# Raw Bass conditioned attention and FFN kernel: revised wait on the shared query/output-projection PSUM bank

A Trainium2 kernel in raw Bass, reviewed for correctness before it was run.

## The reference

~~~python
import numpy as np
import jax
import jax.numpy as jnp
def _softmax(x, axis=-1):
    return jax.nn.softmax(x, axis=axis)
def _gelu(x):
    return jax.nn.gelu(x, approximate=True)
def _silu(x):
    return jax.nn.silu(x)
def _sigmoid(x):
    return jax.nn.sigmoid(x)
def _layernorm(x, axis=-1, eps=1e-05):
    m = jnp.mean(x, axis=axis, keepdims=True)
    v = jnp.var(x, axis=axis, keepdims=True)
    return (x - m) / jnp.sqrt(v + eps)
def _scatter_add(tgt, idx, src, axis=0):
    return tgt.at[idx].add(src)
def _segment_sum(src, seg, n):
    return jax.ops.segment_sum(src, seg, n)
kernel_name = 'mk_adaln_attn_ffn_d1_seqx_r8_b3135d'
def setup_inputs(seed: int=0):
    np.random.seed(seed)
    _w = jnp.asarray
    def _rec_inputs():
        import jax
        import jax.numpy as jnp
        _rk = jax.random.key(seed)
        x = -0.000125 + 0.9999 * jax.random.normal(jax.random.fold_in(_rk, 1), (32, 32, 256), jnp.float32)
        _lenS = 32 - jax.random.randint(jax.random.fold_in(_rk, 7), (32,), 0, max(1, 32 // 4) + 1, jnp.int32)
        _lenS2 = 32 - jax.random.randint(jax.random.fold_in(_rk, 8), (32,), 0, max(1, 32 // 4) + 1, jnp.int32)
        itok_B_0_7 = jax.random.randint(jax.random.fold_in(_rk, 11), (32,), 0, 8, jnp.int32)
        fside_8xS_0 = -0.00162727 + 0.0609077 * jax.random.normal(jax.random.fold_in(_rk, 12), (8, 32), jnp.float32)
        itok_B_1_198 = jax.random.randint(jax.random.fold_in(_rk, 13), (32,), 1, 199, jnp.int32)
        return (x, itok_B_0_7, fside_8xS_0, itok_B_1_198)
    x, itok_B_0_7, fside_8xS_0, itok_B_1_198 = _rec_inputs()
    def _L0_cond_setup():
        import jax, jax.numpy as jnp
        import numpy as np
        B, C, T = (64, 32, 256)
        D, N = (32, 8)
        key = jax.random.key(seed)
        k_x, k_s, k_w, k_b = jax.random.split(key, 4)
        scale = 1.0 / np.sqrt(C)
        x = jax.random.normal(k_x, (B, C, T), dtype=jnp.float32)
        subjects = jax.random.randint(k_s, (B,), 0, N, dtype=jnp.int64)
        weights = jax.random.normal(k_w, (N, C, D), dtype=jnp.float32) * scale
        bias = jax.random.normal(k_b, (N, D), dtype=jnp.float32) * scale
        return {'x': x, 'subjects': subjects, 'weights': weights, 'bias': bias}
    _L0_cond_all = _L0_cond_setup()
    _L0_cond_in = {k: v for k, v in _L0_cond_all.items() if k in ('weights',)}
    del _L0_cond_all
    def _L0_attn_setup():
        import jax, jax.numpy as jnp
        import numpy as np
        B, T, C = (2, 256, 256)
        H, KVH = (16, 4)
        HD = C // H
        REP = H // KVH
        def _alibi_slopes(n_head):
            start = 2.0 ** (-2.0 ** (-(np.log2(n_head) - 3.0)))
            return jnp.asarray([start ** (i + 1) for i in range(n_head)], jnp.float32)
        key = jax.random.key(seed)
        ks = jax.random.split(key, 4)
        sc = 0.02
        return {'x': jax.random.normal(ks[0], (B, T, C), jnp.float32), 'Wq': jax.random.normal(ks[1], (C, C), jnp.float32) * sc, 'Wkv': jax.random.normal(ks[2], (C, HD * KVH * 2), jnp.float32) * sc, 'Wo': jax.random.normal(ks[3], (C, C), jnp.float32) * sc, 'bo': jnp.zeros((C,), jnp.float32)}
    _L0_attn_all = _L0_attn_setup()
    _L0_attn_in = {k: v for k, v in _L0_attn_all.items() if k in ('Wq', 'Wkv', 'Wo', 'bo')}
    del _L0_attn_all
    def _L0_cond2_setup():
        import jax, jax.numpy as jnp
        import numpy as np
        B, C, T = (128, 32, 256)
        S, D = (200, 32)
        key = jax.random.key(seed)
        k1, k2, k3 = jax.random.split(key, 3)
        x = jax.random.normal(k1, (B, C, T), dtype=jnp.float32)
        conditions = jax.random.randint(k2, (B,), 0, S, dtype=jnp.int64)
        weights = jax.random.normal(k3, (S, C, D), dtype=jnp.float32) / jnp.sqrt(jnp.float32(C))
        return {'x': x, 'conditions': conditions, 'weights': weights}
    _L0_cond2_all = _L0_cond2_setup()
    _L0_cond2_in = {k: v for k, v in _L0_cond2_all.items() if k in ('weights',)}
    del _L0_cond2_all
    def _L0_ffn_setup():
        import jax, jax.numpy as jnp
        import numpy as np
        DIM_IN = 256
        DIM_HIDDEN = 1024
        key = jax.random.key(seed)
        k_x, k_g, k_u, k_d = jax.random.split(key, 4)
        s_in = 1.0 / np.sqrt(DIM_IN)
        s_hid = 1.0 / np.sqrt(DIM_HIDDEN)
        x = jax.random.normal(k_x, (4, 256, DIM_IN), dtype=jnp.float32)
        w_gate = jax.random.uniform(k_g, (DIM_HIDDEN, DIM_IN), jnp.float32, -s_in, s_in)
        w_up = jax.random.uniform(k_u, (DIM_HIDDEN, DIM_IN), jnp.float32, -s_in, s_in)
        w_down = jax.random.uniform(k_d, (DIM_IN, DIM_HIDDEN), jnp.float32, -s_hid, s_hid)
        return {'x': x, 'w_gate': w_gate, 'w_up': w_up, 'w_down': w_down}
    _L0_ffn_all = _L0_ffn_setup()
    _L0_ffn_in = {k: v for k, v in _L0_ffn_all.items() if k in ('w_gate', 'w_up', 'w_down')}
    del _L0_ffn_all
    return {'x': x, 'itok_B_0_7': itok_B_0_7, 'fside_8xS_0': fside_8xS_0, 'itok_B_1_198': itok_B_1_198, 'L0_cond_weights': _L0_cond_in['weights'], 'L0_attn_Wq': _L0_attn_in['Wq'], 'L0_attn_Wkv': _L0_attn_in['Wkv'], 'L0_attn_Wo': _L0_attn_in['Wo'], 'L0_attn_bo': _L0_attn_in['bo'], 'L0_cond2_weights': _L0_cond2_in['weights'], 'L0_ffn_w_gate': _L0_ffn_in['w_gate'], 'L0_ffn_w_up': _L0_ffn_in['w_up'], 'L0_ffn_w_down': _L0_ffn_in['w_down']}
def reference(x, itok_B_0_7, fside_8xS_0, itok_B_1_198, L0_cond_weights, L0_attn_Wq, L0_attn_Wkv, L0_attn_Wo, L0_attn_bo, L0_cond2_weights, L0_ffn_w_gate, L0_ffn_w_up, L0_ffn_w_down):
    import jax
    import jax.numpy as jnp
    def _L0_cond_ref(x, subjects, weights, bias):
        import jax, jax.numpy as jnp
        import numpy as np
        B, C, T = (64, 32, 256)
        D, N = (32, 8)
        w = weights[subjects]
        b = bias[subjects]
        out = jnp.einsum('bct,bcd->bdt', x, w)
        out = out + b[:, :, None]
        return out
    def _L0_attn_ref(x, Wq, Wkv, Wo, bo):
        import jax, jax.numpy as jnp
        import numpy as np
        B, T, C = (2, 256, 256)
        H, KVH = (16, 4)
        HD = C // H
        REP = H // KVH
        def _alibi_slopes(n_head):
            start = 2.0 ** (-2.0 ** (-(np.log2(n_head) - 3.0)))
            return jnp.asarray([start ** (i + 1) for i in range(n_head)], jnp.float32)
        Bv, Tv, Cv = x.shape
        q = (x @ Wq).reshape(Bv, Tv, H, HD).transpose(0, 2, 1, 3)
        k, v = jnp.split(x @ Wkv, 2, axis=-1)
        k = k.reshape(Bv, Tv, KVH, HD).transpose(0, 2, 1, 3)
        v = v.reshape(Bv, Tv, KVH, HD).transpose(0, 2, 1, 3)
        qg = q.reshape(Bv, REP, KVH, Tv, HD)
        scores = jnp.einsum('brgtd,bgsd->brgts', qg, k) / jnp.sqrt(jnp.float32(HD))
        idx = jnp.arange(Tv)
        diff = (idx[None, :] - idx[:, None]).astype(jnp.float32)
        slopes = _alibi_slopes(H).reshape(REP, KVH)
        bias = jnp.tril(diff)[None, None] * slopes[:, :, None, None]
        causal = idx[None, :] <= idx[:, None]
        scores = jnp.where(causal[None, None, None], scores + bias[None], -jnp.inf)
        attn = jax.nn.softmax(scores, axis=-1)
        out = jnp.einsum('brgts,bgsd->brgtd', attn, v)
        out = out.reshape(Bv, H, Tv, HD).transpose(0, 2, 1, 3).reshape(Bv, Tv, Cv)
        return out @ Wo + bo
    def _L0_cond2_ref(x, conditions, weights):
        import jax, jax.numpy as jnp
        import numpy as np
        B, C, T = (128, 32, 256)
        S, D = (200, 32)
        w = weights[conditions]
        return jnp.einsum('bct,bcd->bdt', x, w)
    def _L0_ffn_ref(x, w_gate, w_up, w_down):
        import jax, jax.numpy as jnp
        import numpy as np
        DIM_IN = 256
        DIM_HIDDEN = 1024
        gate = jnp.einsum('bsd,hd->bsh', x, w_gate)
        up = jnp.einsum('bsd,hd->bsh', x, w_up)
        gated = jax.nn.silu(gate) * up
        return jnp.einsum('bsh,dh->bsd', gated, w_down)
    x = x + _L0_attn_ref(_L0_cond_ref(x, itok_B_0_7, L0_cond_weights, fside_8xS_0), L0_attn_Wq, L0_attn_Wkv, L0_attn_Wo, L0_attn_bo)
    x = x + _L0_ffn_ref(_L0_cond2_ref(x, itok_B_1_198, L0_cond2_weights), L0_ffn_w_gate, L0_ffn_w_up, L0_ffn_w_down)
    return x
_drawn_inputs = setup_inputs
def setup_inputs(seed=0):
    import zlib
    import numpy as np
    out = dict(_drawn_inputs(seed))
    spreads = {'L0_attn_bo': (0.0, 0.1)}
    factors = {'fside_8xS_0': 8.0, 'L0_attn_Wq': 8.0}
    for name, (base, spread) in spreads.items():
        noise = np.random.default_rng([zlib.crc32(name.encode()), seed]).standard_normal(out[name].shape)
        drawn = base * np.exp(spread * noise) if base else spread * noise
        out[name] = jnp.asarray(drawn.astype(out[name].dtype))
    for name, factor in factors.items():
        out[name] = (out[name] * factor).astype(out[name].dtype)
    return out
~~~

## The kernel before

This version deadlocked:

~~~text
DeadlockException: Deadlock detected!
simulate(): machine quiescent with 36 timeline(s) still parked — deadlock:
  core 0 I-1049: parked on DeviceAcquire { device: Engine { engine: PE, component: WAIT_STAGE }, role: OTHER, parts: DeviceParts { mask: 65535, mode: 0 } }
  core 0 I-1049: parked on SemWait { wait: SyncWait { sync_type: semaphore, id: 157, ant_name: Some("q_ready"), wait_mode: sem_ge_imm, wait_value: Some(4), wait_reg: None }, receive_overhead_ns: 29 }
  core 0 I-1050: parked on DeviceAcquire { device: Engine { engine: PE, component: WAIT_STAGE }, role: OTHER, parts: DeviceParts { mask: 65535, mode: 0 } }
  core 0 I-1051: parked on DeviceAcquire { device: Engine { engine: PE, component: WAIT_STAGE }, role: OTHER, parts: DeviceParts { mask: 65535, mode: 0 } }
  core 0 I-1052: parked on DeviceAcquire { device: Engine { engine: PE, component: WAIT_STAGE }, role: OTHER, parts: DeviceParts { mask: 65535, mode: 0 } }
  core 0 I-1055: parked on DeviceAcquire { device: Engine { engine: PE, component: WAIT_STAGE }, role: OTHER, parts: DeviceParts { mask: 65535, mode: 0 } }
  core 0 I-169: parked on SemWait { wait: SyncWait { sync_type: semaphore, id: 163, ant_name: Some("ghi_ready"), wait_mode: sem_ge_imm, wait_value: Some(7), wait_reg: None }, receive_overhead_ns: 35 }
  core 0 I-171: parked on DeviceAcquire { device: Engine { engine: Pool, component: WAIT_STAGE }, role: OTHER, parts: DeviceParts { mask: 65535, mode: 0 } }
[cut]
~~~

~~~python
from contextlib import ExitStack
import numpy as np
import concourse.bass as bass
from concourse import mybir
F32 = mybir.dt.float32
F32R = mybir.dt.float32r
I32 = mybir.dt.int32
ALU = mybir.AluOpType
ACT = mybir.ActivationFunctionType
AX_X = mybir.AxisListType.X
P = 128
B, T, C = 32, 32, 256
H, KVH = 16, 4
HD = C // H
REP = H // KVH
NSUBJ, NCOND = 8, 200
HID = 1024
GB = P // T
NG = B // GB
CG = 2
NCH = NG // CG
CB = CG * GB
CT = CG * P
KT = C // P
RH = REP // 2
MT = HID // P
GRING = 4
LAG = 2
MASKED = -1.0e38
def tables():
    p = np.arange(P)
    ident = np.eye(P, dtype=np.float32)
    start = 2.0 ** (-2.0 ** (-(np.log2(H) - 3.0)))
    slopes = np.array([start ** (i + 1) for i in range(H)], np.float32)
    g, t = (p // T)[:, None, None, None], (p % T)[:, None, None, None]
    r2, j, s = np.arange(2)[:, None, None], np.arange(RH)[:, None], np.arange(T)
    slope = slopes[(2 * j + r2) * KVH + g]
    alibi = np.where(s <= t, slope * (s - t).astype(np.float32), np.float32(MASKED))
    alibi = np.broadcast_to(alibi, (P, 2, RH, T)).reshape(P, P).astype(np.float32)
    head = (((p // HD) % KVH)[:, None] == np.arange(KVH)).astype(np.float32)
    batch = ((p // T)[:, None] == np.arange(GB)).astype(np.float32)
    row = (p % T)[:, None].astype(np.float32)
    number = p[:, None].astype(np.float32)
    return np.ascontiguousarray(np.concatenate([ident, alibi, head, batch, row, number], axis=1))
NTAB = 2 * P + KVH + GB + 2
def adaln_attn_ffn(nc, x, index, subject_row, side, table, w_cond, w_cond2, w_qkv, w_o, b_o, w_ffn, out):
    ctx = ExitStack()
    with ctx:
        def sb(name, shape, dt=F32):
            return ctx.enter_context(nc.sbuf_tensor(name, shape, dt))
        def bank(name):
            return ctx.enter_context(nc.psum_tensor(name, [P, 512], F32))
        def sem(name):
            return ctx.enter_context(nc.semaphore(name))
        tab = sb("tab", [P, NTAB])
        ident = tab[:, 0:P]
        alibi = tab[:, P:2 * P]
        head_mask = tab[:, 2 * P:2 * P + KVH]
        batch_mask = tab[:, 2 * P + KVH:2 * P + KVH + GB]
        row_of_p = tab[:, 2 * P + KVH + GB:2 * P + KVH + GB + 1]
        number_of_p = tab[:, 2 * P + KVH + GB + 1:NTAB]
        idx_in = sb("idx_in", [P, 2 * NG], I32)
        idx = sb("idx", [P, 2 * NG], I32)
        subj = sb("subj", [NSUBJ, B], I32)
        side_sb = sb("side_sb", [NSUBJ, T])
        onehot = sb("onehot", [NSUBJ, B])
        side_of = sb("side_of", [NSUBJ, B, T])
        ones = sb("ones", [NSUBJ, P])
        bias_bc = sb("bias_bc", [P, B * T])
        wc1 = sb("wc1", [P, NG, T])
        wc2 = sb("wc2", [P, NG, T])
        w1bd = sb("w1bd", [P, NG, GB, T])
        w2bd = sb("w2bd", [P, NG, GB, T])
        wqkv_sb = sb("wqkv_sb", [P, KT, 2 * C])
        wo_sb = sb("wo_sb", [P, KT, C])
        bo_sb = sb("bo_sb", [P, C])
        wf = sb("wf", [P, MT, 3 * C])
        wf_hi = sb("wf_hi", [P, MT, 3 * C], F32R)
        wf_lo = sb("wf_lo", [P, MT, 3 * C], F32R)
        x_sb = sb("x_sb", [P, NG, C])
        xb = sb("xb", [P, NG, C])
        x1 = sb("x1", [P, NG, C])
        yT = sb("yT", [P, 2, KT, CT])
        qz = sb("qz", [P, 2, CB, 2, RH, T])
        kbd = sb("kbd", [P, 2, CB, KVH, T])
        vbdT = sb("vbdT", [P, 2, CB, KVH, T])
        vbd = sb("vbd", [P, 2, CB, P])
        sc = sb("sc", [P, 2, CB, P])
        mx = sb("mx", [P, 2, CB * REP])
        sm = sb("sm", [P, 2, CB * REP])
        rs = sb("rs", [P, 2, CB * REP])
        pT = sb("pT", [P, 2, CB, P])
        aT = sb("aT", [P, 2, RH, CB, T])
        z_hi = sb("z_hi", [P, 2, KT, CT], F32R)
        z_lo = sb("z_lo", [P, 2, KT, CT], F32R)
        sil = sb("sil", [P, 2, CT])
        gated = sb("gated", [P, GRING, CT])
        g_hi = sb("g_hi", [P, GRING, CT], F32R)
        g_lo = sb("g_lo", [P, GRING, CT], F32R)
        out_sb = sb("out_sb", [P, 2, CG, C])
        bank_yz = bank("bank_yz")
        bank_qo = bank("bank_qo")
        bank_kv = bank("bank_kv")
        bank_sp = [bank("bank_sp0"), bank("bank_sp1")]
        bank_gu = [bank("bank_gu0"), bank("bank_gu1")]
        bank_dn = bank("bank_dn")
        ld_idx, ld_tab, ld_subj, ld_side = sem("ld_idx"), sem("ld_tab"), sem("ld_subj"), sem("ld_side")
        ld_x0, ld_x, ld_wqkv = sem("ld_x0"), sem("ld_x"), sem("ld_wqkv")
        ld_wo, ld_bo = sem("ld_wo"), sem("ld_bo")
        ld_wf = [sem(f"ld_wf{m}") for m in range(MT)]
        got_w1 = [sem(f"got_w1_{c}") for c in range(NCH)]
        got_w2 = [sem(f"got_w2_{c}") for c in range(NCH)]
        stored = sem("stored")
        pe_bias, pe_y, pe_q, pe_kv = sem("pe_bias"), sem("pe_y"), sem("pe_q"), sem("pe_kv")
        pe_s, pe_vt, pe_pv = sem("pe_s"), sem("pe_vt"), sem("pe_pv")
        pe_wo, pe_z, pe_gu, pe_dn = sem("pe_wo"), sem("pe_z"), sem("pe_gu"), sem("pe_dn")
        idx_ready, onehot_ready, side_ready = sem("idx_ready"), sem("onehot_ready"), sem("side_ready")
        ones_ready, bias_ready = sem("ones_ready"), sem("bias_ready")
        w1_ready, w2_ready, y_ready = sem("w1_ready"), sem("w2_ready"), sem("y_ready")
        kbd_ready, vbdT_ready = sem("kbd_ready"), sem("vbdT_ready")
        s_turned, s_biased, max_ready = sem("s_turned"), sem("s_biased"), sem("max_ready")
        sum_ready, recip_ready, pT_ready = sem("sum_ready"), sem("recip_ready"), sem("pT_ready")
        x1_ready, zlo_ready, gated_ready = sem("x1_ready"), sem("zlo_ready"), sem("gated_ready")
        out_ready = sem("out_ready")
        q_ready, v_ready, exp_ready, a_ready = sem("q_ready"), sem("v_ready"), sem("exp_ready"), sem("a_ready")
        zhi_ready, silu_ready, ghi_ready, whi_ready = (
            sem("zhi_ready"), sem("silu_ready"), sem("ghi_ready"), sem("whi_ready"))
        qz_zeroed, xb_ready, shifted, normed = sem("qz_zeroed"), sem("xb_ready"), sem("shifted"), sem("normed")
        glo_ready, wlo_ready = sem("glo_ready"), sem("wlo_ready")
        x_rows = x.rearrange("(g p) f -> p g f", p=P)
        out_rows = out.rearrange("(g p) f -> p g f", p=P)
        block = ctx.enter_context(nc.Block())
        @block.sync
        def _(sp):
            sp.dma_start(idx_in[:], index).then_inc(ld_idx, 16)
            sp.dma_start(tab[:], table).then_inc(ld_tab, 16)
            sp.dma_start(subj[:], subject_row).then_inc(ld_subj, 16)
            sp.dma_start(side_sb[:], side).then_inc(ld_side, 16)
            sp.dma_start(x_sb[:, 0:CG, :], x_rows[:, 0:CG, :]).then_inc(ld_x0, 16)
            sp.dma_start(wqkv_sb[:], w_qkv).then_inc(ld_wqkv, 16)
            sp.dma_start(x_sb[:, CG:NG, :], x_rows[:, CG:NG, :]).then_inc(ld_x, 16)
            sp.dma_start(bo_sb[:], b_o).then_inc(ld_bo, 16)
            sp.dma_start(wo_sb[:], w_o).then_inc(ld_wo, 16)
            for m in range(MT):
                sp.dma_start(wf[:, m, :], w_ffn[:, m, :]).then_inc(ld_wf[m], 16)
            for c in range(NCH):
                sp.wait_ge(out_ready, c + 1)
                sp.dma_start(out_rows[:, c * CG:(c + 1) * CG, :], out_sb[:, c % 2]).then_inc(stored, 16)
            sp.wait_ge(stored, 16 * NCH)
        @block.gpsimd
        def _(pool):
            def gather(table_rows, dst, col, grp, done):
                pool.indirect_dma_start(
                    dst[:, grp, :], None, table_rows,
                    bass.IndirectOffsetOnAxis(ap=idx[:, col + grp:col + grp + 1], axis=0)).then_inc(done, 16)
            def gather1(c):
                for grp in range(c * CG, (c + 1) * CG):
                    gather(w_cond.rearrange("n c d -> (n c) d"), wc1, 0, grp, got_w1[c])
            def gather2(c):
                for grp in range(c * CG, (c + 1) * CG):
                    gather(w_cond2.rearrange("n c d -> (n c) d"), wc2, NG, grp, got_w2[c])
            def add_bo(c):
                pool.wait_ge(ld_x, 16)
                pool.wait_ge(ld_x0, 16)
                pool.wait_ge(ld_bo, 16)
                pool.tensor_tensor(xb[:, c * CG:(c + 1) * CG, :], x_sb[:, c * CG:(c + 1) * CG, :],
                                   bo_sb[:].unsqueeze(1).to_broadcast([P, CG, C]), ALU.add).then_inc(xb_ready, 1)
            def split_weights(m):
                pool.wait_ge(whi_ready, m + 1)
                pool.tensor_tensor(wf_lo[:, m, :], wf[:, m, :], wf_hi[:, m, :].bitcast(F32),
                                   ALU.subtract).then_inc(wlo_ready, 1)
            def shift(c, k):
                n = c * CG + k
                pool.wait_ge(max_ready, n + 1)
                v = sc[:, c % 2, k * GB:(k + 1) * GB, :].rearrange("p b (r s) -> p (b r) s", s=T)
                m = mx[:, c % 2, k * GB * REP:(k + 1) * GB * REP]
                pool.tensor_tensor(v, v, m.unsqueeze(2).to_broadcast([P, GB * REP, T]),
                                   ALU.subtract).then_inc(shifted, 1)
            def norm(c, k):
                n = c * CG + k
                pool.wait_ge(recip_ready, n + 1)
                v = sc[:, c % 2, k * GB:(k + 1) * GB, :].rearrange("p b (r s) -> p (b r) s", s=T)
                m = rs[:, c % 2, k * GB * REP:(k + 1) * GB * REP]
                pool.tensor_tensor(v, v, m.unsqueeze(2).to_broadcast([P, GB * REP, T]),
                                   ALU.mult).then_inc(normed, 1)
            def low_gated(i):
                pool.wait_ge(ghi_ready, i + 1)
                pool.tensor_tensor(g_lo[:, i % GRING, :], gated[:, i % GRING, :],
                                   g_hi[:, i % GRING, :].bitcast(F32), ALU.subtract).then_inc(glo_ready, 1)
            pool.wait_ge(idx_ready, 2)
            gather1(0)
            pool.memset(qz[:].rearrange("p a b r j t -> p (a b r j t)"), 0.0).then_inc(qz_zeroed, 1)
            gather1(1)
            gather2(0)
            shift(0, 0)
            shift(0, 1)
            norm(0, 0)
            norm(0, 1)
            add_bo(0)
            split_weights(0)
            shift(1, 0)
            shift(1, 1)
            split_weights(1)
            norm(1, 0)
            norm(1, 1)
            for c in range(NCH):
                for m in range(MT):
                    low_gated(c * MT + m)
                    if c == 0 and m + 2 < MT:
                        split_weights(m + 2)
                    if m == 0 and c + 1 < NCH:
                        add_bo(c + 1)
                        if c == 0:
                            gather1(2)
                        gather2(c + 1)
                    if m == 7 and c == 0:
                        gather1(3)
                    if c + 2 < NCH and m in (3, 4):
                        shift(c + 2, m - 3)
                    if c + 2 < NCH and m in (6, 7):
                        norm(c + 2, m - 6)
        @block.scalar
        def _(act):
            def round_weights(m):
                act.wait_ge(ld_wf[m], 16)
                act.copy(wf_hi[:, m, :], wf[:, m, :]).then_inc(whi_ready, 1)
            def q_out(c):
                act.wait_ge(pe_q, c + 1)
                if c == 0:
                    act.wait_ge(qz_zeroed, 1)
                q = bank_qo[:].rearrange("p (j b t) -> p b j t", j=RH, b=CB)
                for r2 in range(2):
                    rows = slice(64 * r2, 64 * r2 + 64)
                    last = act.activation(qz[rows, c % 2, :, r2, :, :], q[rows], ACT.Copy, scale=HD ** -0.5)
                last.then_inc(q_ready, 1)
            def v_out(c, k):
                act.wait_ge(pe_vt, c * CG + k + 1)
                act.copy(vbd[:, c % 2, k * GB:(k + 1) * GB, :],
                         bank_kv[:].rearrange("p (b n) -> p b n", b=GB)).then_inc(v_ready, 1)
            def exp(c, k):
                act.wait_ge(shifted, c * CG + k + 1)
                v = sc[:, c % 2, k * GB:(k + 1) * GB, :]
                act.activation(v, v, ACT.Exp).then_inc(exp_ready, 1)
            def a_out(c, k):
                act.wait_ge(pe_pv, c * CG + k + 1)
                o = bank_sp[k][:].rearrange("p (b r j t) -> p r j b t", b=GB, r=2, j=RH)
                for r2 in range(2):
                    rows = slice(64 * r2, 64 * r2 + 64)
                    last = act.copy(aT[rows, c % 2, :, k * GB:(k + 1) * GB, :], o[rows, r2])
                last.then_inc(a_ready, 1)
            def z_out(c):
                act.wait_ge(pe_z, c + 1)
                act.copy(z_hi[:, c % 2], bank_yz[:].rearrange("p (f t) -> p f t", f=KT)).then_inc(zhi_ready, 1)
            def silu(i):
                act.wait_ge(pe_gu, i + 1)
                act.activation(sil[:, i % 2, :], bank_gu[i % 2][:, 0:CT], ACT.Silu).then_inc(silu_ready, 1)
            def round_gated(i):
                act.wait_ge(gated_ready, i + 1)
                act.copy(g_hi[:, i % GRING, :], gated[:, i % GRING, :]).then_inc(ghi_ready, 1)
            q_out(0)
            v_out(0, 0)
            v_out(0, 1)
            round_weights(0)
            q_out(1)
            exp(0, 0)
            exp(0, 1)
            v_out(1, 0)
            v_out(1, 1)
            round_weights(1)
            exp(1, 0)
            exp(1, 1)
            a_out(0, 0)
            a_out(0, 1)
            z_out(0)
            for c in range(NCH):
                for m in range(MT):
                    i = c * MT + m
                    silu(i)
                    if c == 0 and m + 2 < MT:
                        round_weights(m + 2)
                    if c + 2 < NCH and m == 1:
                        q_out(c + 2)
                    if c + 2 < NCH and m in (2, 3):
                        v_out(c + 2, m - 2)
                    if c + 2 < NCH and m == 5:
                        exp(c + 2, 0)
                        exp(c + 2, 1)
                    if c + 1 < NCH and m == 4:
                        a_out(c + 1, 0)
                        a_out(c + 1, 1)
                    if c + 1 < NCH and m == 6:
                        z_out(c + 1)
                    round_gated(i)
        @block.vector
        def _(dve):
            def block_diagonal(c, src, dst, got, done):
                dve.wait_ge(got[c], 16 * CG)
                g = slice(c * CG, (c + 1) * CG)
                dve.tensor_tensor(dst[:, g], src[:, g].unsqueeze(2).to_broadcast([P, CG, GB, T]),
                                  batch_mask.unsqueeze(1).unsqueeze(3).to_broadcast([P, CG, GB, T]),
                                  ALU.mult).then_inc(done, 1)
            def bias_out(h):
                dve.wait_ge(pe_bias, h + 1)
                dve.tensor_copy(bias_bc[:, 512 * h:512 * h + 512], bank_sp[h][:]).then_inc(bias_ready, 1)
            def y_out(c):
                dve.wait_ge(pe_y, c + 1)
                dve.wait_ge(bias_ready, 2)
                dve.tensor_tensor(yT[:, c % 2], bank_yz[:].rearrange("p (f t) -> p f t", f=KT),
                                  bias_bc[:, c * CT:(c + 1) * CT].unsqueeze(1).to_broadcast([P, KT, CT]),
                                  ALU.add).then_inc(y_ready, 1)
            def kv_out(c):
                dve.wait_ge(pe_kv, c + 1)
                for n, (dst, done) in enumerate(((kbd, kbd_ready), (vbdT, vbdT_ready))):
                    src = bank_kv[:, n * CT:(n + 1) * CT].rearrange("p (b t) -> p b t", b=CB)
                    dve.tensor_tensor(dst[:, c % 2], src.unsqueeze(2).to_broadcast([P, CB, KVH, T]),
                                      head_mask.unsqueeze(1).unsqueeze(3).to_broadcast([P, CB, KVH, T]),
                                      ALU.mult).then_inc(done, 1)
            def row_max(c, k):
                n = c * CG + k
                v = sc[:, c % 2, k * GB:(k + 1) * GB, :]
                dve.wait_ge(pe_s, n + 1)
                dve.transpose(v.rearrange("p b n -> p (b n)"), bank_sp[k][:]).then_inc(s_turned, 1)
                dve.wait_ge(s_turned, n + 1)
                dve.tensor_tensor(v, v, alibi.unsqueeze(1).to_broadcast([P, GB, P]), ALU.add).then_inc(s_biased, 1)
                dve.wait_ge(s_biased, n + 1)
                dve.tensor_reduce(mx[:, c % 2, k * GB * REP:(k + 1) * GB * REP],
                                  v.rearrange("p b (r s) -> p (b r) s", s=T), AX_X, ALU.max).then_inc(max_ready, 1)
            def row_sum(c, k):
                n = c * CG + k
                cols = slice(k * GB * REP, (k + 1) * GB * REP)
                dve.wait_ge(exp_ready, n + 1)
                dve.tensor_reduce(sm[:, c % 2, cols],
                                  sc[:, c % 2, k * GB:(k + 1) * GB, :].rearrange("p b (r s) -> p (b r) s", s=T),
                                  AX_X, ALU.add).then_inc(sum_ready, 1)
                dve.wait_ge(sum_ready, n + 1)
                dve.reciprocal(rs[:, c % 2, cols], sm[:, c % 2, cols]).then_inc(recip_ready, 1)
            def turn_probs(c, k):
                dve.wait_ge(normed, c * CG + k + 1)
                b = slice(k * GB, (k + 1) * GB)
                dve.transpose(pT[:, c % 2, b, :].rearrange("p b n -> p (b n)"),
                              sc[:, c % 2, b, :].rearrange("p b n -> p (b n)")).then_inc(pT_ready, 1)
            def x1_out(c):
                g = slice(c * CG, (c + 1) * CG)
                dve.wait_ge(pe_wo, c + 1)
                dve.wait_ge(xb_ready, c + 1)
                dve.tensor_tensor(x1[:, g], bank_qo[:].rearrange("p (g f) -> p g f", g=CG), xb[:, g],
                                  ALU.add).then_inc(x1_ready, 1)
            def z_low(c):
                dve.wait_ge(zhi_ready, c + 1)
                dve.tensor_tensor(z_lo[:, c % 2], bank_yz[:].rearrange("p (f t) -> p f t", f=KT),
                                  z_hi[:, c % 2].bitcast(F32), ALU.subtract).then_inc(zlo_ready, 1)
            def gate(i):
                dve.wait_ge(silu_ready, i + 1)
                if i >= GRING:
                    dve.wait_ge(glo_ready, i - GRING + 1)
                dve.tensor_tensor(gated[:, i % GRING, :], bank_gu[i % 2][:, CT:2 * CT], sil[:, i % 2, :],
                                  ALU.mult).then_inc(gated_ready, 1)
            def result(c):
                g = slice(c * CG, (c + 1) * CG)
                dve.wait_ge(pe_dn, c + 1)
                if c >= 2:
                    dve.wait_ge(stored, 16 * (c - 1))
                dve.tensor_tensor(out_sb[:, c % 2], bank_dn[:].rearrange("p (g f) -> p g f", g=CG), x1[:, g],
                                  ALU.add).then_inc(out_ready, 1)
            dve.memset(ones[:], 1.0).then_inc(ones_ready, 1)
            dve.wait_ge(ld_idx, 16)
            dve.wait_ge(ld_tab, 16)
            for n in range(2):
                cols = slice(n * NG, (n + 1) * NG)
                dve.tensor_scalar(idx[:, cols], idx_in[:, cols], float(T), row_of_p, ALU.mult,
                                  ALU.add).then_inc(idx_ready, 1)
            dve.wait_ge(ld_subj, 16)
            dve.tensor_scalar(onehot[:], subj[:], number_of_p[0:NSUBJ], None, ALU.is_equal).then_inc(onehot_ready, 1)
            dve.wait_ge(onehot_ready, 1)
            dve.wait_ge(ld_side, 16)
            dve.tensor_tensor(side_of[:], onehot[:].unsqueeze(2).to_broadcast([NSUBJ, B, T]),
                              side_sb[:].unsqueeze(1).to_broadcast([NSUBJ, B, T]), ALU.mult).then_inc(side_ready, 1)
            block_diagonal(0, wc1, w1bd, got_w1, w1_ready)
            bias_out(0)
            bias_out(1)
            y_out(0)
            kv_out(0)
            row_max(0, 0)
            row_max(0, 1)
            block_diagonal(1, wc1, w1bd, got_w1, w1_ready)
            y_out(1)
            kv_out(1)
            row_sum(0, 0)
            row_sum(0, 1)
            row_max(1, 0)
            row_max(1, 1)
            turn_probs(0, 0)
            turn_probs(0, 1)
            block_diagonal(0, wc2, w2bd, got_w2, w2_ready)
            row_sum(1, 0)
            row_sum(1, 1)
            x1_out(0)
            z_low(0)
            turn_probs(1, 0)
            turn_probs(1, 1)
            for c in range(NCH):
                for m in range(MT):
                    gate(c * MT + m)
                    if m == 0 and c == 0:
                        block_diagonal(2, wc1, w1bd, got_w1, w1_ready)
                    if m == 7 and c == 0:
                        block_diagonal(3, wc1, w1bd, got_w1, w1_ready)
                    if m == 1 and c > 0:
                        result(c - 1)
                    if c + 2 < NCH and m == 0:
                        y_out(c + 2)
                    if c + 2 < NCH and m == 1:
                        kv_out(c + 2)
                    if c + 2 < NCH and m in (2, 3):
                        row_max(c + 2, m - 2)
                    if c + 1 < NCH and m == 4:
                        block_diagonal(c + 1, wc2, w2bd, got_w2, w2_ready)
                    if c + 1 < NCH and m == 5:
                        x1_out(c + 1)
                    if c + 2 < NCH and m in (5, 6):
                        row_sum(c + 2, m - 5)
                    if c + 1 < NCH and m == 6:
                        z_low(c + 1)
                    if c + 2 < NCH and m == 7:
                        turn_probs(c + 2, 0)
                        turn_probs(c + 2, 1)
            result(NCH - 1)
        @block.tensor
        def _(pe):
            def bias_mm():
                pe.wait_ge(side_ready, 1)
                pe.wait_ge(ones_ready, 1)
                for h in range(2):
                    pe.matmul(bank_sp[h][:], ones[:], side_of[:, h * 16:(h + 1) * 16, :].rearrange("n b d -> n (b d)"),
                              start=True, stop=True).then_inc(pe_bias, 1)
            def y_mm(c):
                pe.wait_ge(ld_x0 if c == 0 else ld_x, 16)
                pe.wait_ge(w1_ready, c + 1)
                if c > 1:
                    pe.wait_ge(zlo_ready, c - 1)
                for k in range(CG):
                    for ft in range(KT):
                        last = pe.matmul(bank_yz[:, ft * CT + k * P:ft * CT + (k + 1) * P],
                                         x_sb[:, c * CG + k, ft * P:(ft + 1) * P],
                                         w1bd[:, c * CG + k].rearrange("p b d -> p (b d)"), start=True, stop=True)
                last.then_inc(pe_y, 1)
            def q_mm(c):
                pe.wait_ge(y_ready, c + 1)
                pe.wait_ge(ld_wqkv, 16)
                if c > 1:
                    pe.wait_ge(x1_ready, c - 1)
                for j in range(RH):
                    for ft in range(KT):
                        last = pe.matmul(bank_qo[:, j * CT:(j + 1) * CT], wqkv_sb[:, ft, j * P:(j + 1) * P],
                                         yT[:, c % 2, ft, :], start=(ft == 0), stop=(ft == KT - 1))
                last.then_inc(pe_q, 1)
            def kv_mm(c):
                if c > 0:
                    pe.wait_ge(v_ready, c * CG)
                for n in range(2):
                    for ft in range(KT):
                        last = pe.matmul(bank_kv[:, n * CT:(n + 1) * CT],
                                         wqkv_sb[:, ft, C + n * P:C + (n + 1) * P],
                                         yT[:, c % 2, ft, :], start=(ft == 0), stop=(ft == KT - 1))
                last.then_inc(pe_kv, 1)
            def score_mm(c, k, bank_free, count):
                pe.wait_ge(q_ready, c + 1)
                pe.wait_ge(kbd_ready, c + 1)
                pe.wait_ge(bank_free, count)
                for b in range(GB):
                    last = pe.matmul(bank_sp[k][:, b * P:(b + 1) * P],
                                     kbd[:, c % 2, k * GB + b].rearrange("p g s -> p (g s)"),
                                     qz[:, c % 2, k * GB + b].rearrange("p r j t -> p (r j t)"),
                                     start=True, stop=True)
                last.then_inc(pe_s, 1)
            def turn_v(c, k):
                pe.wait_ge(vbdT_ready, c + 1)
                if k > 0:
                    pe.wait_ge(v_ready, c * CG + k)
                for b in range(GB):
                    last = pe.transpose(bank_kv[:, b * P:(b + 1) * P],
                                        vbdT[:, c % 2, k * GB + b].rearrange("p g s -> p (g s)"), ident)
                last.then_inc(pe_vt, 1)
            def pv_mm(c, k, scores_read):
                pe.wait_ge(pT_ready, c * CG + k + 1)
                pe.wait_ge(v_ready, c * CG + k + 1)
                pe.wait_ge(s_turned, scores_read)
                for b in range(GB):
                    last = pe.matmul(bank_sp[k][:, b * P:(b + 1) * P], vbd[:, c % 2, k * GB + b, :],
                                     pT[:, c % 2, k * GB + b, :], start=True, stop=True)
                last.then_inc(pe_pv, 1)
            def wo_mm(c):
                pe.wait_ge(a_ready, (c + 1) * CG)
                pe.wait_ge(ld_wo, 16)
                pe.wait_ge(q_ready, min(c + 3, NCH) if c > 0 else 2)
                for k in range(CG):
                    for j in range(RH):
                        last = pe.matmul(bank_qo[:, k * C:(k + 1) * C],
                                         aT[:, c % 2, j, k * GB:(k + 1) * GB, :].rearrange("p b t -> p (b t)"),
                                         wo_sb[:, j, :], start=(j == 0), stop=(j == RH - 1))
                last.then_inc(pe_wo, 1)
            def z_mm(c):
                pe.wait_ge(x1_ready, c + 1)
                pe.wait_ge(w2_ready, c + 1)
                for k in range(CG):
                    for ft in range(KT):
                        last = pe.matmul(bank_yz[:, ft * CT + k * P:ft * CT + (k + 1) * P],
                                         x1[:, c * CG + k, ft * P:(ft + 1) * P],
                                         w2bd[:, c * CG + k].rearrange("p b d -> p (b d)"), start=True, stop=True)
                last.then_inc(pe_z, 1)
            def up_mm(i):
                c, m = i // MT, i % MT
                pe.wait_ge(zlo_ready, c + 1)
                pe.wait_ge(wlo_ready, m + 1)
                if i > 1:
                    pe.wait_ge(gated_ready, i - 1)
                for n in range(2):
                    at = 0
                    for ft in range(KT):
                        cols = slice((n * KT + ft) * P, (n * KT + ft + 1) * P)
                        for w, z in ((wf_hi, z_hi), (wf_hi, z_lo), (wf_lo, z_hi)):
                            last = pe.matmul(bank_gu[i % 2][:, n * CT:(n + 1) * CT], w[:, m, cols],
                                             z[:, c % 2, ft, :], start=(at == 0), stop=(at == 3 * KT - 1))
                            at += 1
                last.then_inc(pe_gu, 1)
            def down_mm(i):
                c, m = i // MT, i % MT
                pe.wait_ge(glo_ready, i + 1)
                if m == 0 and c > 0:
                    pe.wait_ge(out_ready, c)
                for k in range(CG):
                    for n, (g, w) in enumerate(((g_hi, wf_hi), (g_hi, wf_lo), (g_lo, wf_hi))):
                        last = pe.matmul(bank_dn[:, k * C:(k + 1) * C], g[:, i % GRING, k * P:(k + 1) * P],
                                         w[:, m, 2 * C:3 * C], start=(m == 0 and k == 0 and n == 0),
                                         stop=(m == MT - 1 and n == 2), skip_group_check=True)
                if m == MT - 1:
                    last.then_inc(pe_dn, 1)
            pe.wait_ge(ld_tab, 16)
            bias_mm()
            y_mm(0)
            q_mm(0)
            kv_mm(0)
            score_mm(0, 0, bias_ready, 1)
            score_mm(0, 1, bias_ready, 2)
            turn_v(0, 0)
            turn_v(0, 1)
            y_mm(1)
            q_mm(1)
            kv_mm(1)
            score_mm(1, 0, s_turned, 1)
            score_mm(1, 1, s_turned, 2)
            turn_v(1, 0)
            turn_v(1, 1)
            pv_mm(0, 0, 3)
            pv_mm(0, 1, 4)
            wo_mm(0)
            z_mm(0)
            for i in range(NCH * MT + LAG):
                c, m = i // MT, i % MT
                if i < NCH * MT:
                    up_mm(i)
                if i >= LAG:
                    down_mm(i - LAG)
                if c + 2 < NCH:
                    if m == 0:
                        y_mm(c + 2)
                    if m == 1:
                        q_mm(c + 2)
                        kv_mm(c + 2)
                    if m in (2, 3):
                        score_mm(c + 2, m - 2, a_ready, (c + 1) * CG - 1 + (m - 2))
                        turn_v(c + 2, m - 2)
                if c + 1 < NCH:
                    if m == 4:
                        scores_read = (min(c + 2, NCH - 1) + 1) * CG
                        pv_mm(c + 1, 0, scores_read - 1)
                        pv_mm(c + 1, 1, scores_read)
                    if m == 5:
                        wo_mm(c + 1)
                    if m == 6:
                        z_mm(c + 1)
def kernel(**inputs):
    import concourse.bacc as bacc
    from concourse.bass_utils import run_bass_kernel_spmd
    def lay(a):
        return np.ascontiguousarray(a)
    a = {k: np.asarray(v) for k, v in inputs.items()}
    x = a["x"].reshape(B * T, C)
    index = [np.repeat(a[n].reshape(NG, GB).T, T, axis=0) for n in ("itok_B_0_7", "itok_B_1_198")]
    wk, wv = a["L0_attn_Wkv"][:, :KVH * HD], a["L0_attn_Wkv"][:, KVH * HD:]
    w_qkv = np.concatenate([a["L0_attn_Wq"], wk, wk, wv, wv], axis=1).reshape(KT, P, 2 * C)
    gate_up = [a[n].reshape(MT, P, KT, P).transpose(3, 0, 2, 1).reshape(P, MT, C)
               for n in ("L0_ffn_w_gate", "L0_ffn_w_up")]
    down = a["L0_ffn_w_down"].reshape(C, MT, P).transpose(2, 1, 0)
    arrays = {
        "x": lay(x),
        "index": lay(np.concatenate(index, axis=1)),
        "subject_row": lay(np.broadcast_to(a["itok_B_0_7"], (NSUBJ, B))),
        "side": lay(a["fside_8xS_0"]),
        "table": tables(),
        "w_cond": lay(a["L0_cond_weights"]),
        "w_cond2": lay(a["L0_cond2_weights"]),
        "w_qkv": lay(w_qkv.transpose(1, 0, 2)),
        "w_o": lay(a["L0_attn_Wo"].reshape(KT, P, C).transpose(1, 0, 2)),
        "b_o": lay(np.broadcast_to(a["L0_attn_bo"], (P, C))),
        "w_ffn": lay(np.concatenate(gate_up + [down], axis=2)),
    }
    nc = bacc.Bacc("TRN2", target_bir_lowering=False, num_devices=1)
    aps = [nc.dram_tensor(f"in_{k}", v.shape, mybir.dt.from_np(v.dtype), kind="ExternalInput").ap()
           for k, v in arrays.items()]
    out = nc.dram_tensor("out_x", (B * T, C), F32, kind="ExternalOutput").ap()
    adaln_attn_ffn(nc, *aps, out)
    r = run_bass_kernel_spmd(nc, [{f"in_{k}": v for k, v in arrays.items()}], core_ids=[0])
    return r.results[0]["out_x"].reshape(B, T, C)
~~~

## The change

The kernel runs conditioned attention and a gated FFN over four chunks of 256 tokens. It software-pipelines five engines with hand-written semaphores. `bank_qo` holds both the query projection and the attention output projection, so `wo_mm` must wait until the latest query has left the bank. The change sets that wait to `min(c + 2, NCH)`, so that `wo_mm(c)` follows `q_out(c + 1)`, the last query projected before it in PE order.

~~~diff
--- before.py
+++ after.py
@@ -491,9 +491,9 @@
                 last.then_inc(pe_pv, 1)
             def wo_mm(c):
                 pe.wait_ge(a_ready, (c + 1) * CG)
                 pe.wait_ge(ld_wo, 16)
-                pe.wait_ge(q_ready, min(c + 3, NCH) if c > 0 else 2)
+                pe.wait_ge(q_ready, min(c + 2, NCH))
                 for k in range(CG):
                     for j in range(RH):
                         last = pe.matmul(bank_qo[:, k * C:(k + 1) * C],
                                          aT[:, c % 2, j, k * GB:(k + 1) * GB, :].rearrange("p b t -> p (b t)"),
~~~

## The check

The check is the build for the chip, then a run in the instruction-level simulator with its race detector on. The run must end, and the outputs must be finite and agree with the reference within bounds. The ways it can end:

A. it passes
B. a data race: two accesses to the same memory (SBUF, PSUM or DRAM) that nothing orders, a PSUM bank conflict among them
C. a semaphore race: a wait that different increments can meet, or an increment or clear that is not ordered with a wait and can change what the wait sees
D. deadlock or hang: instructions wait on each other for ever, whether the build finds the cycle, the simulator stops, or the run times out
E. NaN or inf turns up in an output or on the way
F. wrong values: finite, but they differ from the reference by more than the check allows
G. a read of memory that was never written or still holds another tile's data, or an access out of bounds
H. the build refuses the kernel: no space, an operand or instruction that the hardware rules do not allow, or a check of the builder such as low-precision accumulation
I. the chip stops the program with an error

## The review, before the run

**Changed wait.** PE uses `bank_qo` in the order q0, q1, wo0, q2, wo1, q3, wo2, wo3. The new thresholds for `wo_mm(0..3)` are 2, 3, 4, 4.
- `wo_mm(1)` runs at i=5. It needs `q_out(2)`, which ACT issues at c=0, m=1 after `q_mm(2)` at i=1. The old value 4 needed `q_mm(3)` at i=9, hence the deadlock.
- `wo_mm(2)` at i=13 needs `q_out(3)`, issued at c=1, m=1.
- `wo_mm(3)` has no new query before it, but it must follow the read in `x1_out(2)`. PE already passed `pe.wait_ge(x1_ready, c + 1)` in `z_mm(2)`.
- `q_mm(2)` and `q_mm(3)` wait for `x1_ready` 1 and 2. `q_mm(1)` follows `score_mm(0, 0)`, which waited for `q_ready`.

**Progress past the old stop.**
- At i=6, `z_mm(1)` needs `x1_ready` 2 and `w2_ready` 2, from DVE at m=5 and m=4.
- At i=8, `up_mm(8)` needs `zlo_ready` 2, from DVE at m=6. `y_mm(3)` needs `w1_ready` 4, fed by `gather1(3)` after `low_gated(7)`; `gate(7)` precedes `block_diagonal(3, ...)`, so there is no cycle.
- `result(0)` needs `down_mm(7)` at i=9. `down_mm(8)` at i=10 needs `out_ready` 1.
- The last trips, i=32 and 33, issue only `down_mm(30)` and `down_mm(31)`. No cycle found.

**PSUM banks.**
- `bank_sp`: `pv_mm(1..3)` wait for `s_turned` 5/6, 7/8, 7/8. `pv_mm(3)` follows `a_out(2)` through `wo_mm(2)`'s `a_ready` 6. Safe.
- `bank_yz`: `y_mm` waits for `zlo_ready`. `z_mm(3)` follows `up_mm(16)`, which waited for `zlo_ready` 3. Safe.
- `bank_gu`: `up_mm(i)` waits for `gated_ready` i-1, and that gate followed the silu read. Safe.
- `bank_kv`: `vbdT_ready` and `v_ready` order both reuses. Safe.
- `bank_dn`: one start per chunk clears the written-bits of the whole bank, so the second half's first matmul overwrites. This is the idiom the Trainium skill's "PSUM — Partial Sum Buffer" page allows.

**SBUF rings.** `gated` waits for `glo_ready`. `g_hi` slot i%4 is rewritten only after `up_mm(i)`, which PE runs after `down_mm(i-3)`. `sil`, `z_hi`, `yT`, `qz`, `pT` and `aT` are ordered through PE. DVE's own read-after-write pairs have `s_turned`, `s_biased` and `sum_ready`.

**Layout and numerics.** Head index (2j+r2)*4+g agrees in q, alibi, `aT` and Wo. The gather rows, the 32x32 transposes and the `w_ffn` packing match the reference. MASKED = -1e38 stays finite and its exp is 0. The hi/lo split drops only lo*lo. `qz` is zeroed before use.

**Least trusted place: `stored`.** All four output stores increment this one semaphore by 16. DVE waits at intermediate values: `dve.wait_ge(stored, 16 * (c - 1))`, so 16 in `result(2)` and 32 in `result(3)`.

SP issues store 1 after `sp.wait_ge(out_ready, c + 1)` with value 2. That value comes from `result(1)`, which waits only on `pe_dn`. Nothing between store 0 and store 1 waits for store 0 to complete, so both may be in flight at the wait for 16. Eight engine completions from each would also make 16 while store 0 is still reading `out_sb[:, 0]`, which `result(2)` then overwrites. Stores 1 and 2 stand the same way before the wait for 32.

The Trainium skill's "DMA: Bandwidth & Descriptors" page says completion is not FIFO per issuing engine and asks for one semaphore per in-flight slot. The loads obey this: `ld_wf[m]`, `got_w1[c]` and `got_w2[c]` are separate and waited at their full totals. The stores do not. One semaphore per `out_sb` slot would give every wait a unique set of increments.

The stores are far apart in time, so values should come out right. The old run stopped at i=5, before any `result`, so it says nothing about this wait. What remains open is whether the detector treats stores on one queue as ordered.

Chances: A 38%, B 5%, C 48%, D 3%, E 1%, F 3%, G 1%, H 1%, I 0%.

Forecast: C

## The result

The version failed with a semaphore race.

~~~text
SemaphoreRace: DVE (I-733) waits for semaphore $125 stored >= 16, which can be met by SP (I-70) (incremented it to 16) and also by SP (I-72) (incremented it to 32): on hardware the wait may pass after either.
~~~

## The repair

A later version passed the same check. Against the failing version:

~~~diff
--- before.py
+++ after.py
@@ -110,7 +110,7 @@
         ld_wf = [sem(f"ld_wf{m}") for m in range(MT)]
         got_w1 = [sem(f"got_w1_{c}") for c in range(NCH)]
         got_w2 = [sem(f"got_w2_{c}") for c in range(NCH)]
-        stored = sem("stored")
+        stored = [sem(f"stored{n}") for n in range(2)]
         pe_bias, pe_y, pe_q, pe_kv = sem("pe_bias"), sem("pe_y"), sem("pe_q"), sem("pe_kv")
         pe_s, pe_vt, pe_pv = sem("pe_s"), sem("pe_vt"), sem("pe_pv")
         pe_wo, pe_z, pe_gu, pe_dn = sem("pe_wo"), sem("pe_z"), sem("pe_gu"), sem("pe_dn")
@@ -145,8 +145,9 @@
                 sp.dma_start(wf[:, m, :], w_ffn[:, m, :]).then_inc(ld_wf[m], 16)
             for c in range(NCH):
                 sp.wait_ge(out_ready, c + 1)
-                sp.dma_start(out_rows[:, c * CG:(c + 1) * CG, :], out_sb[:, c % 2]).then_inc(stored, 16)
-            sp.wait_ge(stored, 16 * NCH)
+                sp.dma_start(out_rows[:, c * CG:(c + 1) * CG, :], out_sb[:, c % 2]).then_inc(stored[c % 2], 16)
+            for n in range(2):
+                sp.wait_ge(stored[n], 16 * NCH // 2)
         @block.gpsimd
         def _(pool):
             def gather(table_rows, dst, col, grp, done):
@@ -359,7 +360,7 @@
                 g = slice(c * CG, (c + 1) * CG)
                 dve.wait_ge(pe_dn, c + 1)
                 if c >= 2:
-                    dve.wait_ge(stored, 16 * (c - 1))
+                    dve.wait_ge(stored[c % 2], 16 * (c // 2))
                 dve.tensor_tensor(out_sb[:, c % 2], bank_dn[:].rearrange("p (g f) -> p g f", g=CG), x1[:, g],
                                   ALU.add).then_inc(out_ready, 1)
             dve.memset(ones[:], 1.0).then_inc(ones_ready, 1)
~~~

## Why

**The fault.** All four output stores raise one semaphore: `sp.dma_start(out_rows[:, c * CG:(c + 1) * CG, :], out_sb[:, c % 2]).then_inc(stored, 16)`. DVE waits on it at intermediate values with `dve.wait_ge(stored, 16 * (c - 1))`. That gives 16 in `result(2)` and 32 in `result(3)`. Only `result(2)` waits for 16, so it is the waiter in the message.

**Order of events.**
1. `result(0)`, at c=1, m=1 of the DVE loop, raises `out_ready` to 1. SP issues store 0 from `out_sb[:, 0]`.
2. `result(1)`, at c=2, m=1, waits for `pe_dn` only, since the `stored` wait starts at c >= 2. It raises `out_ready` to 2.
3. SP passes `sp.wait_ge(out_ready, c + 1)` with value 2 and issues store 1 from `out_sb[:, 1]`. Nothing has waited for store 0 to finish.
4. `result(2)`, at c=3, m=1, waits for 16 and then overwrites `out_sb[:, 0]`.

At step 4 both stores may be in flight, and 16 can be made up of increments from both. The message names exactly these two increments, to 16 and to 32. By the counts they are stores 0 and 1. Store 2 is no candidate, because it needs `out_ready` 3, which `result(2)` raises only after its wait.

By the code, the wait for 32 in `result(3)` has the same weakness with store 2. The tool text shows only the wait for 16.

SP's closing `sp.wait_ge(stored, 16 * NCH)` asks for 64, the total of all four stores, and is sound.

**The changed line plays no part.** The store and wait lines are the same in the version before. That version stopped on `q_ready` 4 in `wo_mm(1)`, at i=5. The first `result` comes at c=1, m=1, so the deadlock hid this fault. The new `wo_mm` threshold let the run reach it.

**The repair.** It cures the fault.
- `stored = [sem(f"stored{n}") for n in range(2)]` and `.then_inc(stored[c % 2], 16)` give each `out_sb` slot its own semaphore. Stores 0 and 2 raise `stored[0]`, and stores 1 and 3 raise `stored[1]`.
- `dve.wait_ge(stored[c % 2], 16 * (c // 2))` asks for 16 in both cases. In `result(2)` only store 0 can supply it, because store 2 waits for `out_ready` 3, which this same `result` raises. In `result(3)` only store 1 can, because store 3 waits for `out_ready` 4.
- The two closing waits, `sp.wait_ge(stored[n], 16 * NCH // 2)`, each ask for 32, the full total of two stores. The single closing wait was sound before, and it changes only because the semaphore was split.

Every wait now stands at the full count of the stores on its own semaphore that can have been issued by then, and each DVE wait guards the slot that DVE then overwrites. All lines of this diff serve the split, and none touches anything else. The repaired version passed, with the `wo_mm` line as changed here.

**Not settled.** Whether the failing version's output values were right is not shown. Nor is it shown whether the wait for 32 would have been reported had the wait for 16 been mended alone.

## On a chip

Harm is possible in principle: the Trainium skill's "DMA: Bandwidth & Descriptors" page says that a DMA's engines finish independently and that two DMAs in flight on one semaphore can fill each other's count. `result(2)` could then overwrite `out_sb[:, 0]` while a slow engine still reads store 0, which would put wrong values in chunk 0's output. The two lie sixteen gate trips apart in the code, so it would take a very late engine; not run on a chip.

## The review in hindsight

The review forecast C and named the cause. The deciding step was to ask what lies between the two stores: "Nothing between store 0 and store 1 waits for store 0 to complete, so both may be in flight at the wait for 16." It followed `out_ready` 2 back to `result(1)` and saw that this call waits only on `pe_dn`. It also saw that the old deadlock could not vouch for a wait that lay beyond it. The split it proposed, one semaphore per `out_sb` slot, is the repair that passed.

It left 38% on a pass because it could not tell whether the detector treats stores on one queue as ordered. The message answers that: with two stores from SP on one semaphore, the wait is taken as able to pass after either. The remark that Stores 1 and 2 "stand the same way before the wait for 32" follows from the code but was not reported by the tool.

## What to carry to other kernels

When several DMAs raise one semaphore and nothing between them waits for the earlier ones to complete, list for each wait every DMA that may have been issued by then; the wait is sound only at their full total. Issue from one queue does not order their completions, so in a ring of buffers whose DMAs may be in flight together, give a wait meant for one slot's DMA that slot's own semaphore; check also that the next DMA on it is issued only after the wait, or after a wait for the earlier DMA to complete. When a change lifts a deadlock, review everything behind the old stopping point as code that has never been run.
